# A change to a kernel

A Trainium2 kernel in Tile for eight cores. Each change is traced through the code before it is run; then its result is given, and at the end why.

## The inputs

From the reference program:

~~~python
kernel_name = 'mk_adj_preln_d1_adj_256_335a5b'
_drawn_inputs = setup_float32
def setup_float32(seed: int = 0):
    np.random.seed(seed)
    _w = jnp.asarray
    def _rec_inputs():
        import jax
        import jax.numpy as jnp
        _gk = jax.random.key(0)
        x = -0.000929 + 1 * jax.random.normal(jax.random.fold_in(_gk, 1), (8192, 256), jnp.float32)
        _a = jax.random.bernoulli(jax.random.fold_in(_gk, 2), 0.00390625, (8192, 8192))
        _a = jnp.logical_or(_a, jnp.eye(8192, dtype=bool))
        _af = _a.astype(jnp.float32)
        _af = _af * jax.random.uniform(jax.random.fold_in(_gk, 3), (8192, 8192), jnp.float32, 0.05, 1)
        adj = _af
        return x, adj
    x, adj = _rec_inputs()
    def _L0_gnn_setup():
        import jax, jax.numpy as jnp
        import numpy as np
        N = 4096
        IN = 256
        H = 8
        D = 32
        ALPHA = 0.2
        key = jax.random.key(0)
        ks = jax.random.split(key, 9)
        xav = lambda k, sh: jax.random.normal(k, sh, jnp.float32) * np.float32(np.sqrt(2.0 / (sh[0] + sh[-1])))
        return {'x': jax.random.normal(ks[0], (N, IN), jnp.float32), 'adj_matrix': jax.random.uniform(ks[1], (N, N), jnp.float32), 'W': xav(ks[2], (H * D, IN)), 'We': xav(ks[3], (H, 1)), 'be': jnp.zeros((H,), jnp.float32), 'a_src': xav(ks[4], (H, D)), 'a_dst': xav(ks[5], (H, D)), 'Wr': xav(ks[6], (H * D, IN)), 'br': jnp.zeros((H * D,), jnp.float32)}
    _L0_gnn_all = _L0_gnn_setup()
    _L0_gnn_in = {k: v for k, v in _L0_gnn_all.items() if k in ('W', 'We', 'be', 'a_src', 'a_dst', 'Wr', 'br', )}
    del _L0_gnn_all
    return {
        "x": x,
        "adj": adj,
        "L0_gnn_W": _L0_gnn_in["W"],
        "L0_gnn_We": _L0_gnn_in["We"],
        "L0_gnn_be": _L0_gnn_in["be"],
        "L0_gnn_a_src": _L0_gnn_in["a_src"],
        "L0_gnn_a_dst": _L0_gnn_in["a_dst"],
        "L0_gnn_Wr": _L0_gnn_in["Wr"],
        "L0_gnn_br": _L0_gnn_in["br"],
    }
def setup_float32(seed=0):
    import zlib
    import numpy as np
    out = dict(_drawn_inputs(seed))
    spreads = {'L0_gnn_be': (0.0, 0.8), 'L0_gnn_br': (0.0, 0.1)}
    factors = {'L0_gnn_We': 3.947, 'L0_gnn_a_src': 2.776}
    for name, (base, spread) in spreads.items():
        noise = np.random.default_rng([zlib.crc32(name.encode()), seed]).standard_normal(out[name].shape)
        drawn = base * np.exp(spread * noise) if base else spread * noise
        out[name] = jnp.asarray(drawn.astype(out[name].dtype))
    for name, factor in factors.items():
        out[name] = (out[name] * factor).astype(out[name].dtype)
    return out
def setup_inputs():
    return {k: jnp.asarray(v).astype(jnp.bfloat16) for k, v in setup_float32(0).items()}
~~~

## The kernel

This version passes the check below.

~~~python
import collections
import contextlib
import concourse.bass as bass
from concourse import mybir
BF = mybir.dt.bfloat16
F16 = mybir.dt.float16
F32 = mybir.dt.float32
U32 = mybir.dt.uint32
ACT = mybir.ActivationFunctionType
ALU = mybir.AluOpType
AX = mybir.AxisListType
NCORE = 8
N = 8192
R = N // NCORE
NT = R // 128
F = 256
H = 8
D = 32
FH = F + H
TW = FH
PW = F + 2 * H
NP = 32
GQ = 4
HP = NP // GQ
KR = 36
KL = 40
L = 56
KO = L - KR
CG = KR - KO
NS = NP + KR
NFL = 64 + CG + 2
BIG = 1.0e30
FMIN = 1.17549435e-38
def input_shard_spec():
    return {
        "x": (("core_a", "core_b", "hbm"), None),
        "adj": (("core_a", "core_b", "hbm"), None),
    }
def kernel(tc, ins, outs):
    nc = tc.nc
    x, adj = ins["x"], ins["adj"]
    W, We, be = ins["L0_gnn_W"], ins["L0_gnn_We"], ins["L0_gnn_be"]
    a_src, a_dst = ins["L0_gnn_a_src"], ins["L0_gnn_a_dst"]
    Wr, br = ins["L0_gnn_Wr"], ins["L0_gnn_br"]
    out = outs[0]
    groups = [list(range(NCORE))]
    table = nc.dram_tensor("node_table", [N, TW], BF)
    oall = nc.dram_tensor("out_all", [NT, NCORE, 128, F], BF)
    xrd = nc.dram_tensor("residual", [NT, 128, F], F32)
    lbounce = nc.dram_tensor("lbounce", [NT, 128 * NP], F16)
    adjv = adj[:, :].rearrange("(t p) c -> p t c", p=128)
    outer = contextlib.ExitStack()
    es = contextlib.ExitStack()
    with outer, es:
        cst = outer.enter_context(tc.sbuf_pool(name="cst", bufs=1))
        pad = es.enter_context(tc.sbuf_pool(name="pad", bufs=3))
        pc = es.enter_context(tc.sbuf_pool(name="pc", bufs=2))
        pO = es.enter_context(tc.sbuf_pool(name="pO", bufs=1))
        ET = mybir.EngineType
        with tc.manual_schedule(engines={ET.Pool}):
            ident = cst.tile([128, 128], BF, name="ident")
            nc.gpsimd.memset(ident[:], 0.0)
            nc.gpsimd.affine_select(out=ident[:], in_=ident[:], compare_op=ALU.not_equal, fill=1.0, base=0,
                                    pattern=[[-1, 128]], channel_multiplier=1)
            hmask = cst.tile([128, 2, H], BF, name="hmask")
            nc.gpsimd.memset(hmask[:], 1.0)
            nc.gpsimd.affine_select(out=hmask[:], in_=hmask[:], compare_op=ALU.is_ge, fill=0.0, base=0,
                                    pattern=[[128, 2], [-D, H]], channel_multiplier=1)
            nc.gpsimd.affine_select(out=hmask[:], in_=hmask[:], compare_op=ALU.is_ge, fill=0.0, base=D - 1,
                                    pattern=[[-128, 2], [D, H]], channel_multiplier=-1)
            pks = []
            for hf in range(2):
                pk = cst.tile([128, 4096], U32, name=f"pk{hf}")
                nc.gpsimd.iota(pk[:], pattern=[[1024, 4], [1, 8], [8, 128]], base=hf * 4096, channel_multiplier=0)
                pks.append(pk)
        w_f = cst.tile([128, H], F32, name="w_f")
        id16 = cst.tile([128, 128], F16, name="id16")
        wI = cst.tile([128, H, 128], BF, name="wI")
        w_bf = cst.tile([128, H], BF, name="w_bf")
        nc.scalar.dma_start(out=w_bf[:], in_=We[:, :].rearrange("h o -> o h").to_broadcast([128, H]))
        with tc.manual_schedule(engines={ET.Pool}):
            nc.gpsimd.tensor_copy(w_f[:], w_bf[:])
            nc.gpsimd.tensor_copy(id16[:], ident[:])
            for h in range(H):
                nc.gpsimd.tensor_scalar(wI[:, h, :], ident[:], w_f[:, h:h + 1], None, op0=ALU.mult)
        pcol_i = cst.tile([128, 2], mybir.dt.int32, name="pcol_i")
        nc.gpsimd.iota(pcol_i[:], pattern=[[1, 2]], base=0, channel_multiplier=8)
        pcol = cst.tile([128, 2], F32, name="pcol")
        nc.vector.tensor_copy(pcol[:], pcol_i[:])
        ones1 = cst.tile([1, 128], BF, name="ones1")
        nc.vector.memset(ones1[:], 1.0)
        onec = cst.tile([128, 1], BF, name="onec")
        nc.vector.memset(onec[:], 1.0)
        s_hl = cst.tile([128, NT, 2, H], BF, name="s_hl")
        T = cst.tile([128, NCORE, NT * TW], BF, name="T")
        pD = es.enter_context(tc.sbuf_pool(name="pD", bufs=4))
        early = contextlib.ExitStack()
        pE = early.enter_context(tc.sbuf_pool(name="pE", bufs=8))
        a_early = []
        def load(t, i, pool):
            a_in = pool.tile([128, 2048], BF, name="a_in")
            nc.sync.dma_start(out=a_in[:], in_=adjv[:, t, i * 2048:(i + 1) * 2048])
            return a_in
        lists, gds, jfs, a_next = {}, {}, {}, []
        fl = cst.tile([128, NFL], F32, name="fl")
        nc.gpsimd.memset(fl[:], 0.0)
        def load_piece(t, c):
            a_in = a_next.pop(0) if a_next else pad.tile([128, 1024], BF, name="a_pc")
            nc.sync.dma_start(out=a_in[:], in_=adjv[:, t, c * 1024:(c + 1) * 1024])
            return a_in
        def pack_piece(c, a_in):
            hi = pks[c // 4][:].bitcast(BF).rearrange("p (c two) -> p c two", two=2)[:, :, 1]
            c0 = (c % 4) * 1024
            nc.scalar.activation(hi[:, c0:c0 + 1024], a_in, ACT.Relu)
        def top(s, cands):
            c0 = s % 32 * 128
            nc.vector.max(cands[:, s, :], pks[s // 32][:].bitcast(F32)[:, c0:c0 + 128])
        pend = collections.deque()
        def fill(n):
            for _ in range(min(n, len(pend))):
                pend.popleft()()
        def merge(t, cands):
            sl = pc.tile([128, NP + KL], F32, name="sl", bufs=8)
            res = pc.tile([128, 168], F32, name="res", bufs=1)
            lu = pc.tile([128, NP], U32, name="lu")
            lf = pc.tile([128, NP], F16, name="lf")
            c4 = cands[:].rearrange("p (a b) k -> p a b k", b=2)
            V = nc.vector
            do = pend.append
            do(lambda: V.tensor_tensor(res[:, 0:32], c4[:, :, 0, 0], c4[:, :, 1, 0], op=ALU.min))
            do(lambda: V.tensor_copy(res[:, 32:160].rearrange("p (k s) -> p k s", k=2),
                                     cands[:].rearrange("p s k -> p k s")[:, 1:3, :]))
            do(lambda: V.max(res[:, 160:168], cands[:, :, 3:8]))
            do(lambda: V.tensor_tensor(fl[:, 0:64], fl[:, 0:64], cands[:, :, 7], op=ALU.max))
            do(lambda: V.tensor_tensor(sl[:, 0:NP], c4[:, :, 0, 0], c4[:, :, 1, 0], op=ALU.max))
            def round_max(r):
                return lambda: V.max(sl[:, NP + 8 * r:NP + 8 * r + 8], res[:])
            def round_drop(r):
                return lambda: V.match_replace(res[:], sl[:, NP + 8 * r:NP + 8 * r + 8], res[:], 0.0)
            extra = [
                lambda: V.tensor_scalar(lu[:], sl[:, 0:NP].bitcast(U32), 0x3F9, None, op0=ALU.bitwise_and),
                lambda: V.tensor_copy(lf[:], lu[:]),
                lambda: nc.scalar.dma_start(out=lbounce[t, :].rearrange("(g p s) -> p g s", g=GQ, p=128),
                                            in_=lf[:].rearrange("p (g s) -> p g s", g=GQ)),
            ]
            do(lambda: V.tensor_tensor(fl[:, NFL - 1:NFL], fl[:, NFL - 1:NFL], res[:, 167:168], op=ALU.max))
            for r in range(KL // 8):
                do(round_max(r))
                if r < KL // 8 - 1:
                    if extra:
                        do(extra.pop(0))
                    do(round_drop(r))
            pend.extend(extra)
            if t % 2:
                do(lambda: V.tensor_copy(res[:, 0:KR], sl[:, NP:NS][:, ::-1]))
            do(lambda: V.tensor_tensor(fl[:, 64:65], fl[:, 64:65], sl[:, NP + KR:NP + KR + 1], op=ALU.max))
            if t % 2:
                do(lambda: V.tensor_copy(sl[:, NP:NS], res[:, 0:KR]))
            av = sl[:].bitcast(BF).rearrange("p (k two) -> p k two", two=2)[:, 0:NS, 1]
            lists[t] = (sl, av)
        def gather_rows(idx, n, name, bufs):
            gs = []
            for k0 in range(0, n, n // 2):
                g = pD.tile([128, n // 2, TW], BF, name=name, bufs=bufs)
                for k in range(n // 2):
                    nc.gpsimd.indirect_dma_start(
                        out=g[:, k, :], out_offset=None, in_=table[:, :],
                        in_offset=bass.IndirectOffsetOnAxis(ap=idx[:, k0 + k:k0 + k + 1], axis=0))
                gs.append(g)
            return gs
        def gather_own(idx):
            return gather_rows(idx, KO, "GO", 7)
        def gather_first(sl, av):
            ji = pc.tile([128, KR], U32, name="ji", bufs=8)
            nc.vector.tensor_scalar(ji[:], sl[:, NP:NS].bitcast(U32), 0x1FFF, None, op0=ALU.bitwise_and)
            jf = pc.tile([128, CG], F32, name="jf", bufs=4)
            nc.vector.scalar_tensor_tensor(jf[:], av[:, NP + KO:NS], 0.0, ji[:, KO:KR], op0=ALU.is_gt, op1=ALU.mult)
            return gather_own(ji), jf
        def gather_rest(slB, avB, avA, jfA):
            ji = pc.tile([128, KR], U32, name="ji", bufs=8)
            nc.vector.tensor_scalar(ji[:], slB[:, NP:NS].bitcast(U32), 0x1FFF, None, op0=ALU.bitwise_and)
            jf = pc.tile([128, CG], F32, name="jf", bufs=4)
            nc.vector.scalar_tensor_tensor(jf[:], avB[:, NP:NP + CG], 0.0, ji[:, 0:CG], op0=ALU.is_gt, op1=ALU.mult)
            nc.vector.tensor_tensor(jf[:], jf[:], jfA[:], op=ALU.add)
            idx = pc.tile([128, CG], U32, name="idx", bufs=4)
            nc.vector.tensor_scalar(idx[:], jf[:], float(N - 1), None, op0=ALU.min)
            ov = pc.tile([128, CG], F32, name="ov", bufs=1)
            nc.vector.scalar_tensor_tensor(ov[:], avA[:, NP + KO:NS], 0.0, avB[:, NP:NP + CG], op0=ALU.is_gt, op1=ALU.mult)
            nc.vector.tensor_tensor(fl[:, 65:65 + CG], fl[:, 65:65 + CG], ov[:], op=ALU.max)
            return [gather_rows(idx, CG, "GS", 4), gather_own(ji[:, CG:KR])]
        def finish_prep(t, cands):
            merge(t, cands)
            def gathers():
                u = t // 2
                if t % 2 == 0:
                    g0, jfs[u] = gather_first(*lists[t])
                    gds[u] = [g0]
                else:
                    gds[u] += gather_rest(*lists[t], lists[t - 1][1], jfs[u])
            pend.append(gathers)
        def new_cands():
            return pc.tile([128, 64, 8], F32, name="cands", bufs=1)
        ms = es.enter_context(tc.manual_schedule(engines={ET.DVE, ET.Activation, ET.PE}))
        with tc.sbuf_pool(name="pa", bufs=1) as pa, tc.sbuf_pool(name="pa2", bufs=3) as pa2, \
                tc.psum_pool(name="ppa", bufs=2) as ppa:
            tb = pa.tile([128, NT, TW], BF, name="tb")
            xs = pa.tile([128, NT, F], BF, name="xs")
            xv = x[:, :].rearrange("(t p) f -> p t f", p=128)
            nc.sync.dma_start(out=xs[:, 0:4, :], in_=xv[:, 0:4, :])
            nc.sync.dma_start(out=xs[:, 4:8, :], in_=xv[:, 4:8, :])
            af = pa.tile([128, 2, 2], BF, name="af")
            nc.scalar.dma_start(out=af[:, 0, :], in_=a_dst[:, :].rearrange("(c q) d -> (q d) c", c=2))
            nc.scalar.dma_start(out=af[:, 1, :], in_=a_src[:, :].rearrange("(c q) d -> (q d) c", c=2))
            w_nat = pa.tile([128, 2, F], BF, name="w_nat")
            nc.sync.dma_start(out=w_nat[:], in_=W[:, :].rearrange("(c p) k -> p c k", p=128))
            brow = pa.tile([1, PW + F], BF, name="brow")
            nc.vector.memset(brow[:], 0.0)
            nc.scalar.dma_start(out=brow[:, FH:PW], in_=be[:].unsqueeze(0))
            nc.scalar.dma_start(out=brow[:, PW:PW + F], in_=br[:].unsqueeze(0))
            wr_nat = pa.tile([128, 2, F], BF, name="wr_nat")
            nc.scalar.dma_start(out=wr_nat[:], in_=Wr[:, :].rearrange("(c p) k -> p c k", p=128))
            a_early = [load(i // 4, i % 4, pE) for i in range(8)]
            mv = pa.tile([128, NT, 2], F32, name="mv")
            sd = pa.tile([128, NT], F32, name="sd")
            rs = pa.tile([128, NT], F32, name="rs")
            nb = pa.tile([128, NT], F32, name="nb")
            def stats(ts):
                sts = [pa2.tile([128, 6], F32, name="st", bufs=4) for _ in ts]
                for t, st in zip(ts, sts):
                    nc.vector.bn_stats(st[:], xs[:, t, :])
                for t, st in zip(ts, sts):
                    nc.vector.bn_aggr(mv[:, t, :], st[:])
            def deviation(qs):
                nc.vector.tensor_scalar(sd[:, qs], mv[:, qs, 1], 1e-5, None, op0=ALU.add)
                nc.scalar.activation(sd[:, qs], sd[:, qs], ACT.Sqrt)
            def scales(qs):
                nc.vector.reciprocal(rs[:, qs], sd[:, qs])
                nc.vector.scalar_tensor_tensor(nb[:, qs], mv[:, qs, 0], -1.0, rs[:, qs], op0=ALU.mult, op1=ALU.mult)
            wT = pa.tile([128, 2, PW + F], BF, name="wT")
            def weights(src, off):
                for kc in range(2):
                    pt = ppa.tile([128, 2, 128], BF, name="pt")
                    for oc in range(2):
                        nc.tensor.transpose(pt[:, oc, :], src[:, oc, kc * 128:(kc + 1) * 128], ident[:])
                    nc.vector.tensor_copy(wT[:, kc, off:off + F], pt[:].rearrange("p c k -> p (c k)"))
                    if off == 0:
                        pw = ppa.tile([128, 2 * H], F32, name="psc")
                        for oc in range(2):
                            nc.tensor.matmul(pw[:], w_nat[:, oc, kc * 128:(kc + 1) * 128],
                                             ablk[:, oc, :, :].rearrange("p j h -> p (j h)"),
                                             start=oc == 0, stop=oc == 1)
                        nc.vector.tensor_copy(wT[:, kc, F:F + 2 * H], pw[:])
            yT = pa.tile([128, NT, 2, 128], BF, name="yT")
            tabv = table[:, :].rearrange("(r p t) c -> r p t c", r=NCORE, p=128)
            HT = NT // 2
            incs, pts, phs = [], {}, {}
            pieces = collections.deque((t, c) for t in range(2) for c in range(8))
            early_cands = new_cands()
            segs = collections.deque(range(64))
            def early_pack():
                if pieces:
                    t, c = pieces.popleft()
                    pack_piece(c, a_early[4 * t + c // 2][:, c % 2 * 1024:c % 2 * 1024 + 1024])
            def early_top(n):
                for _ in range(min(n, len(segs))):
                    top(segs.popleft(), early_cands)
            def scaled_rows(t):
                y = pa2.tile([128, F], BF, name="y")
                nc.vector.tensor_scalar(y[:], xs[:, t, :], rs[:, t:t + 1], nb[:, t:t + 1], op0=ALU.mult, op1=ALU.add)
                pts[t] = ppa.tile([128, 2, 128], BF, name="pt")
                for kc in range(2):
                    nc.tensor.transpose(pts[t][:, kc, :], y[:, kc * 128:(kc + 1) * 128], ident[:])
            def project(t):
                nc.vector.tensor_scalar(yT[:, t, :, :], pts.pop(t)[:], 0.0, None, op0=ALU.max)
                ph = ppa.tile([128, F], F32, name="ph")
                psc = ppa.tile([128, 2 * H], F32, name="psc")
                phs[t] = ph, psc
                for kc in range(2):
                    nc.tensor.matmul(ph[:], yT[:, t, kc, :], wT[:, kc, 0:F], start=kc == 0, stop=kc == 1)
                for kc in range(2):
                    nc.tensor.matmul(psc[:], yT[:, t, kc, :], wT[:, kc, F:PW], start=kc == 0, stop=False)
                nc.tensor.matmul(psc[:], ones1[:], brow[:, F:PW], start=False, stop=True)
            def rows_out(t):
                ph, psc = phs.pop(t)
                nc.scalar.copy(tb[:, t, 0:F], ph[:])
                nc.vector.tensor_scalar(tb[:, t, F:FH].bitcast(F16), psc[:, 0:H], -6.0e4, 6.0e4, op0=ALU.max, op1=ALU.min)
                nc.vector.tensor_copy(s_hl[:, t, 0, :], psc[:, H:2 * H])
                early_top(1)
                nc.vector.tensor_tensor(s_hl[:, t, 1, :], psc[:, H:2 * H], s_hl[:, t, 0, :], op=ALU.subtract)
                if t % HT == HT - 1:
                    incs.append(cc.remote_dma_broadcast_einops(
                        tabv[:, :, t + 1 - HT:t + 1, :].rearrange("r p t c -> r p (t c)"),
                        tb[:, t + 1 - HT:t + 1, :].rearrange("p t c -> p (t c)"),
                        remote_sem=rv, repeat="R p f -> S R p f"))
            lo, hi = slice(0, 4), slice(4, 8)
            stats(range(4))
            deviation(lo)
            stats(range(4, 8))
            deviation(hi)
            ablk = pa.tile([128, 2, 2, H], BF, name="ablk")
            for j in range(2):
                nc.vector.tensor_tensor(ablk[:, :, j, :], hmask[:], af[:, j, :].unsqueeze(2).to_broadcast([128, 2, H]),
                                        op=ALU.mult)
            weights(w_nat, 0)
            scales(lo)
            scales(hi)
            scaled_rows(0)
            scaled_rows(1)
            early_pack()
            with tc.collective(replica_groups=groups, shared_outs=[table[:, :]], sems=1) as cc:
                (rv,) = cc.sems
                for t in range(NT):
                    project(t)
                    if t + 2 < NT:
                        scaled_rows(t + 2)
                    early_top(1)
                    if t > 0:
                        rows_out(t - 1)
                    early_top(1)
                    early_pack()
                rows_out(NT - 1)
                cc.wait_inc(rv, sum(incs), acquire=[table[:, :]])
            early_top(2)
            weights(wr_nat, PW)
            xq = pa.tile([128, NT, F], F32, name="xq")
            a_next += [pad.tile([128, 1024], BF, name="a_pc") for _ in range(3)]
            for t in range(NT):
                pr = ppa.tile([128, F], F32, name="ph")
                for kc in range(2):
                    nc.tensor.matmul(pr[:], yT[:, t, kc, :], wT[:, kc, PW:PW + F], start=kc == 0, stop=False)
                nc.tensor.matmul(pr[:], ident[:], xs[:, t, :], start=False, stop=False)
                nc.tensor.matmul(pr[:], ones1[:], brow[:, PW:PW + F], start=False, stop=True)
                nc.scalar.copy(xq[:, t, :], pr[:])
            nc.scalar.dma_start(out=xrd[:, :, :].rearrange("t p f -> p t f"), in_=xq[:])
            for a_in in a_next:
                nc.scalar.copy(a_in[:, 0:1], xq[:, NT - 1, 0:1])
        early_top(64)
        finish_prep(0, early_cands)
        for _ in range(4):
            early_pack()
        fill(5)
        early_cands = new_cands()
        segs += range(64)
        while pend:
            fill(1)
            early_top(1)
            if len(segs) % 8 == 0:
                early_pack()
        while segs:
            early_top(1)
            if len(segs) % 8 == 0:
                early_pack()
        finish_prep(1, early_cands)
        fill(5)
        early.close()
        SPLIT = ((0, NP), (NP, NS))
        def empty_slots(t):
            mk = pc.tile([128, NS], BF, name="mk")
            nc.vector.tensor_scalar(mk[:], lists[t][1], 0.0, -BIG, op0=ALU.is_le, op1=ALU.mult)
            return mk
        def score0(t, b, mk):
            av = lists[t][1]
            k0, k1 = SPLIT[b]
            n = k1 - k0
            zp = psZ.tile([128, n, H], F32, name=f"zp{b}")
            nc.tensor.matmul(zp[:], ident[:], mk[:, k0:k1].unsqueeze(2).to_broadcast([128, n, H]), start=True, stop=False)
            for q in range(2):
                nc.tensor.matmul(zp[:], ident[:], s_hl[:, t, q, :].unsqueeze(1).to_broadcast([128, n, H]),
                                 start=False, stop=False)
            for h in range(H):
                nc.tensor.matmul(zp[:, :, h], wI[:, h, :], av[:, k0:k1], start=False, stop=False)
            return zp
        def add_target(zp, run):
            g, n, z0 = run
            b = int(z0 >= NP)
            k = z0 - SPLIT[b][0]
            nc.tensor.matmul(zp[:, k:k + n, :], id16[:], g[:, 0:n, F:FH].bitcast(F16), start=False,
                             stop=z0 + n == SPLIT[b][1])
        def onehot_masks(t, hf):
            n = 128 * NP // 2
            bc = pB.tile([128, n], F16, name="bc")
            nc.sync.dma_start(out=bc[:], in_=lbounce[t, hf * n:(hf + 1) * n].unsqueeze(0).to_broadcast([128, n]))
            oh = pB.tile([128, 2, n], BF, name="oh")
            for b in range(2):
                nc.vector.tensor_scalar(oh[:, b, :], bc[:], pcol[:, b:b + 1], None, op0=ALU.is_equal)
            return oh
        FIRST_PK = (NT - 2) * GQ + 1
        def onehot_rows(t, oh, g):
            p = t * GQ + g
            if p < FIRST_PK:
                G = pG.tile([128, HP, TW], BF, name="G")[:]
            elif p < FIRST_PK + 6:
                v = pks[(p - FIRST_PK) // 3][:].bitcast(BF)
                k0 = (p - FIRST_PK) % 3 * HP * TW
                G = v[:, k0:k0 + HP * TW].rearrange("p (s c) -> p s c", c=TW)
            else:
                G = pG.tile([128, HP, TW], BF, name="G")[:]
            ohv = oh[:].rearrange("p b (g e s) -> p b g e s", g=GQ // 2, s=HP)
            for s2 in range(HP // 2):
                pg = psG.tile([128, 2, 512], F32, name="pg")
                for q in range(2):
                    s = 2 * s2 + q
                    for b in range(2):
                        blk = 2 * (g * HP + s) + b
                        nc.tensor.matmul(pg[:, q, 0:TW], ohv[:, b, g % (GQ // 2), :, s],
                                         T[:, blk // NT, (blk % NT) * TW:(blk % NT + 1) * TW],
                                         start=b == 0, stop=b == 1)
                nc.scalar.copy(G[:, 2 * s2:2 * s2 + 2, :], pg[:, :, 0:TW])
            return G
        def new_z():
            return pc.tile([128, NS, H], F32, name="z", bufs=1)
        def leaky(z, zp, b):
            k0, k1 = SPLIT[b]
            nc.vector.tensor_tensor(z[:, k0:k1, :], z[:, k0:k1, :], zp[:], op=ALU.max)
        def scaled(z, zp, b):
            k0, k1 = SPLIT[b]
            nc.scalar.activation(z[:, k0:k1, :], zp[:], ACT.Copy, scale=0.2)
        def exps(z, P2, k0, k1, nm, l2):
            nc.vector.tensor_reduce(nm, z[:, k0:k1, :].rearrange("p k h -> p h k"), axis=AX.X, op=ALU.max, negate=True)
            for h in range(H):
                nc.scalar.activation(P2[:, k0:k1, h, :], z[:, k0:k1, h].unsqueeze(2).to_broadcast([128, k1 - k0, 2]),
                                     ACT.Exp, bias=nm[:, h:h + 1], accum_out=l2[:, h:h + 1])
        def new_weights():
            P2 = pc.tile([128, NS, H, 2], BF, name="P2")
            nm = pc.tile([128, 2, H], F32, name="nm", bufs=3)
            l2 = pc.tile([128, 2, H], F32, name="l2", bufs=3)
            return P2, nm, l2
        def weigh(P2, acc, run, shared, first=0, end=NS, later=False):
            g, n, z0 = run
            p2 = P2[:, z0:z0 + n, :, :]
            if shared is None:
                dst = g
            else:
                dst = shared
            v = lambda ap: ap[:, 0:n, 0:F].rearrange("p k (h d two) -> p k h d two", h=H, two=2)
            nc.vector.tensor_tensor(v(dst[:]), v(g[:]), p2.unsqueeze(3).to_broadcast([128, n, H, D // 2, 2]), op=ALU.mult)
            def add():
                for k in range(n):
                    nc.tensor.matmul(acc, ident[:], dst[:, k, 0:F], start=z0 + k == first, stop=z0 + k == end - 1)
            if later:
                return add
            add()
        def joint(nm, l2):
            nM = pc.tile([128, H], F32, name="nM", bufs=1)
            cw = pc.tile([128, 2, H], F32, name="cw")
            lc = pc.tile([128, 2, H], F32, name="lc", bufs=1)
            ls = pc.tile([128, H], F32, name="ls", bufs=1)
            two = lambda v: v[:].unsqueeze(1).to_broadcast([128, 2, H])
            return [
                lambda: nc.vector.tensor_tensor(nM[:], nm[:, 0, :], nm[:, 1, :], op=ALU.min),
                lambda: nc.vector.tensor_tensor(cw[:], two(nM), nm[:], op=ALU.subtract),
                lambda: nc.scalar.activation(cw[:], cw[:], ACT.Exp),
                lambda: nc.vector.tensor_tensor(lc[:], l2[:], cw[:], op=ALU.mult),
                lambda: nc.vector.tensor_tensor(ls[:], lc[:, 0, :], lc[:, 1, :], op=ALU.add),
                lambda: nc.vector.reciprocal(ls[:], ls[:]),
                lambda: nc.vector.tensor_tensor(cw[:], cw[:], two(ls), op=ALU.mult),
            ], cw
        def by_head(dst, acc, w):
            nc.vector.scalar_tensor_tensor(dst.rearrange("p (h d) -> p h d", h=H),
                                           acc.rearrange("p (h d) -> p h d", h=H), 2.0,
                                           w.unsqueeze(2).to_broadcast([128, H, D]), op0=ALU.mult, op1=ALU.mult)
        def normalize(t, accs, xr, l2, cw=None):
            o1 = pO.tile([128, F], F32, name="o1")
            if cw is None:
                rl = pc.tile([128, H], F32, name="rl")
                nc.vector.reciprocal(rl[:], l2[:, 0, :])
                by_head(o1[:], accs[0], rl[:])
            else:
                by_head(o1[:], accs[0], cw[:, 0, :])
                nc.vector.tensor_tensor(xr[:], xr[:], o1[:], op=ALU.add)
                by_head(o1[:], accs[1], cw[:, 1, :])
            ot = pO.tile([128, F], BF, name="ot", bufs=2)
            nc.vector.tensor_tensor(ot[:], o1[:], xr[:], op=ALU.add)
            with tc.collective(replica_groups=groups, shared_outs=[oall[t, :, :, :]], sems=1) as cc:
                (rv,) = cc.sems
                inc = cc.remote_dma_broadcast_einops(oall[t, :, :, :], ot[:], remote_sem=rv, repeat="R p f -> S R p f")
                cc.wait_inc(rv, inc, acquire=[oall[t, :, :, :]])
        def store(t, queue=nc.sync):
            queue.dma_start(out=out[:, :].rearrange("(r t p) f -> t r p f", r=NCORE, p=128)[t, :, :, :],
                              in_=oall[t, :, :, :])
        pG = es.enter_context(tc.sbuf_pool(name="pG", bufs=9))
        pB = es.enter_context(tc.sbuf_pool(name="pB", bufs=2))
        psG = es.enter_context(tc.psum_pool(name="psG", bufs=2))
        psA = es.enter_context(tc.psum_pool(name="psA", bufs=2))
        psZ = es.enter_context(tc.psum_pool(name="psZ", bufs=1))
        def first_rows(t):
            ohs = [onehot_masks(t, 0), onehot_masks(t, 1)]
            return [onehot_rows(t, ohs[g * 2 // GQ], g) for g in range(GQ)]
        def load_T(r):
            nc.sync.dma_start(out=T[:, r, :], in_=table[r * R:(r + 1) * R, :].rearrange("(p t) c -> p (t c)", p=128))
        todo = [(t, i) for t in range(2, NT) for i in range(4)]
        loads = collections.deque()
        state = {"load": 0, "pack": 0, "top": 0}
        def next_load():
            k = state["load"]
            if k < 2 * len(todo):
                loads.append(load_piece(todo[k // 2][0], k % 8))
                state["load"] += 1
        def next_pack():
            k = state["pack"]
            if k < 2 * len(todo):
                pack_piece(k % 8, loads.popleft()[:])
                state["pack"] += 1
                next_load()
        def next_top():
            k = state["top"]
            if k < len(todo):
                t, i = todo[k]
                if i == 0:
                    fill(5)
                    state["cands"] = new_cands()
                for q in range(16):
                    top(16 * i + q, state["cands"])
                    fill(1)
                state["top"] += 1
                next_pack()
                next_pack()
                if i == 3:
                    finish_prep(t, state["cands"])
        for _ in range(3):
            next_load()
        for i in range(6):
            next_pack()
            load_T(i)
        load_T(6)
        load_T(7)
        for i in range(4):
            next_top()
        fill(len(pend))
        mk = empty_slots(0)
        zps = [score0(0, b, mk) for b in range(2)]
        G = {0: first_rows(0)}
        row_queue = collections.deque((t, g) for t in range(1, NT) for g in range(GQ))
        halves = {}
        def produce(n):
            ps = [row_queue.popleft() for _ in range(n)]
            for t, g in ps:
                if g % (GQ // 2) == 0:
                    halves[t, g * 2 // GQ] = onehot_masks(t, g * 2 // GQ)
            for t, g in ps:
                G.setdefault(t, []).append(onehot_rows(t, halves[t, g * 2 // GQ], g))
        for i in range(4):
            next_top()
        fill(len(pend))
        own = ((KO // 2, KO // 2, CG // 2, CG // 2), (CG // 2, CG // 2, KO // 2, KO // 2))
        def slots(t):
            far = gds[t // 2][t % 2] + gds[t // 2][t % 2 + 1]
            return [(g, HP, HP * i) for i, g in enumerate(G[t])] + [(g, n, NP + z0) for g, n, z0 in zip(far, own[t % 2], (0, own[t % 2][0], 2 * own[t % 2][0], KR - own[t % 2][3]))]
        runs = slots(0)
        for run in runs:
            add_target(zps[int(run[2] >= NP)], run)
        z = new_z()
        for b in range(2):
            scaled(z, zps[b], b)
            leaky(z, zps[b], b)
        wts = new_weights()
        exps(z, wts[0], 0, NS, wts[1][:, 0, :], wts[2][:, 0, :])
        mk = empty_slots(1)
        zps = [score0(1, b, mk) for b in range(2)]
        prev = None
        quota = [4, 4, 3, 3, 2, 0, 0, 0]
        def open_tile(t):
            xr = pO.tile([128, F], F32, name="xr", bufs=2)
            nc.sync.dma_start(out=xr[:], in_=xrd[t, :, :])
            if t > 1:
                store(t - 2)
            return xr, psA.tile([128, 2, F], F32, name="acc")
        for t in range(NT - 3):
            xr, acc = open_tile(t)
            apart = [runs[i - GQ][0] if t % 2 == 0 and i >= GQ + 2 else None for i in range(len(runs))]
            P2 = wts[0]
            w = lambda i: weigh(P2, acc[:, 0, :], runs[i], apart[i])
            tops = quota[t]
            most = 2
            if t == NT - 4:
                most = 3
                while tops > 0:
                    next_top()
                    tops -= 1
            produce(3)
            if tops > 0:
                next_top()
            fill(most)
            w(0)
            produce(1)
            nruns = slots(t + 1)
            fill(most)
            w(1)
            fill(most)
            if prev is not None:
                normalize(*prev)
            if tops > 1:
                next_top()
            fill(most)
            w(2)
            for run in nruns[:GQ]:
                add_target(zps[0], run)
            fill(most)
            w(3)
            fill(most)
            nz = new_z()
            scaled(nz, zps[0], 0)
            for run in nruns[GQ:]:
                add_target(zps[1], run)
            scaled(nz, zps[1], 1)
            if tops > 2:
                next_top()
            fill(most)
            if tops > 3:
                next_top()
            fill(most)
            w(4)
            fill(most)
            if t < 2:
                produce(1)
            w(5)
            leaky(nz, zps[0], 0)
            fill(most - 1)
            leaky(nz, zps[1], 1)
            fill(most - 1)
            prev = (t, [acc[:, 0, :]], xr, wts[2])
            wts = new_weights()
            exps(nz, wts[0], 0, NS, wts[1][:, 0, :], wts[2][:, 0, :])
            fill(most)
            w(6)
            fill(most)
            w(7)
            runs = nruns
            fill(len(pend))
            if t == 4:
                marks = mark(tc, fl, groups, cst)
            mk = empty_slots(t + 2)
            zps = [score0(t + 2, b, mk) for b in range(2)]
        def far_scores(nz, zp, w, parts):
            for run in parts:
                add_target(zp, run)
            scaled(nz, zp, 1)
            leaky(nz, zp, 1)
            exps(nz, w[0], NP, NS, w[1][:, 1, :], w[2][:, 1, :])
        tA, tB, tC = NT - 3, NT - 2, NT - 1
        xr, acc = open_tile(tA)
        P2 = wts[0]
        w = lambda i, later=False: weigh(P2, acc[:, 0, :], runs[i], None, later=later)
        produce(1)
        w(0)
        produce(1)
        w(1)
        produce(1)
        normalize(*prev)
        w(2)
        nruns = slots(tB)
        for run in nruns[:GQ]:
            add_target(zps[0], run)
        nz = new_z()
        scaled(nz, zps[0], 0)
        produce(1)
        w(3)
        w(4)
        w(5)
        adds = [w(6, True), w(7, True)]
        for run in nruns[GQ:]:
            add_target(zps[1], run)
        scaled(nz, zps[1], 1)
        adds.pop(0)()
        adds.pop(0)()
        for b in range(2):
            leaky(nz, zps[b], b)
        prev = (tA, [acc[:, 0, :]], xr, wts[2])
        wts = new_weights()
        exps(nz, wts[0], 0, NS, wts[1][:, 0, :], wts[2][:, 0, :])
        mk = empty_slots(tC)
        zps = [score0(tC, b, mk) for b in range(2)]
        xr, acc = open_tile(tB)
        runs, P2 = nruns, wts[0]
        w = lambda i, later=False: weigh(P2, acc[:, 0, :], runs[i], runs[i - GQ][0] if i >= GQ + 2 else None, later=later)
        produce(1)
        w(0)
        produce(1)
        nruns = slots(tC)
        w(1)
        for run in nruns[:GQ]:
            add_target(zps[0], run)
        normalize(*prev)
        w(2)
        nz = new_z()
        scaled(nz, zps[0], 0)
        w(3)
        w(4)
        wtsB, wts = wts, new_weights()
        leaky(nz, zps[0], 0)
        exps(nz, wts[0], 0, NP, wts[1][:, 0, :], wts[2][:, 0, :])
        w(5)
        w(6)
        w(7)
        prev = (tB, [acc[:, 0, :]], xr, wtsB[2])
        for run in nruns[GQ:]:
            add_target(zps[1], run)
        scaled(nz, zps[1], 1)
        leaky(nz, zps[1], 1)
        exps(nz, wts[0], NP, NS, wts[1][:, 1, :], wts[2][:, 1, :])
        runs = nruns
        xr, acc = open_tile(tC)
        P2, nm, l2 = wts
        last = psG.tile([128, 2, 512], F32, name="pg")
        accs = [acc[:, 0, :], last[:, 0, 0:F]]
        for i in range(GQ):
            weigh(P2, accs[0], runs[i], None, 0, NP)
            if i == 1:
                normalize(*prev)
        steps, cw = joint(nm, l2)
        for i in range(GQ, 8):
            weigh(P2, accs[1], runs[i], None, NP, NS)
            for _ in range(3):
                if steps:
                    steps.pop(0)()
            if i == 6:
                store(NT - 2, nc.scalar)
            if i == 5:
                pf = mark_matmul(tc, marks, onec, psG)
        normalize(tC, accs, xr, l2, cw)
        total = mark_sum(tc, pf, cst)
        store(NT - 1, nc.scalar)
        es.close()
        over = nc.values_load(total[0:1, 0:1], min_val=0, max_val=1 << 20)
        with tc.If(over > 0):
            with tc.sbuf_pool(name="again", bufs=1) as again, tc.psum_pool(name="agp", bufs=1) as agp:
                full = recount(tc, adj, fl, again)
                total2 = mark_sum(tc, mark_matmul(tc, mark(tc, full, groups, again), onec, agp), again)
                over2 = nc.values_load(total2[0:1, 0:1], min_val=0, max_val=1 << 20)
            with tc.If(over2 > 0):
                dense(tc, adj, out, T, ident, id16, wI, s_hl, xrd, groups)
def mark(tc, fl, groups, pool):
    nc = tc.nc
    fm = pool.tile([128, 1], F32, name="fm")
    nc.vector.tensor_reduce(fm[:], fl[:], axis=AX.X, op=ALU.max)
    fb = pool.tile([128, 2], BF, name="fb")
    nc.vector.tensor_scalar(fb[:], fm[:].to_broadcast([128, 2]), FMIN, None, op0=ALU.is_ge)
    fa = pool.tile([128, NCORE, 2], BF, name="fa")
    with tc.collective(replica_groups=groups, shared_outs=[fa[:]], sems=1) as cc:
        (rv,) = cc.sems
        inc = cc.remote_dma_broadcast_einops(fa[:], fb[:], remote_sem=rv, repeat="R p f -> S p R f")
        cc.wait_inc(rv, inc, acquire=[fa[:]])
    return fa
def mark_matmul(tc, fa, onec, psum):
    pf = psum.tile([128, 2, 512], F32, name="pg")
    tc.nc.tensor.matmul(pf[0:1, 0, 0:NCORE], onec[:], fa[:, :, 0], start=True, stop=True)
    return pf
def mark_sum(tc, pf, pool):
    nc = tc.nc
    fs = pool.tile([1, 1], F32, name="fs")
    nc.vector.tensor_reduce(fs[:], pf[0:1, 0, 0:NCORE], axis=AX.X, op=ALU.add)
    fi = pool.tile([1, 1], mybir.dt.int32, name="fi")
    nc.vector.tensor_copy(fi[:], fs[:])
    return fi
def recount(tc, adj, fl, pool):
    nc = tc.nc
    fx = pool.tile([128, NFL], F32, name="fx")
    nc.vector.tensor_copy(fx[:, 64:NFL], fl[:, 64:NFL])
    nc.vector.memset(fx[:, 0:64], 0.0)
    with tc.For_i(0, NT, 1) as i:
        a = pool.tile([128, 64, 128], BF, name="a")
        nc.sync.dma_start(out=a[:].rearrange("p s c -> p (s c)"), in_=adj[bass.ds(i * 128, 128), :])
        nc.vector.tensor_scalar(a[:], a[:], 0.0, None, op0=ALU.is_gt)
        n = pool.tile([128, 64], F32, name="n")
        nc.vector.tensor_reduce(n[:], a[:], axis=AX.X, op=ALU.add)
        nc.vector.scalar_tensor_tensor(fx[:, 0:64], n[:], 8.5, fx[:, 0:64], op0=ALU.is_gt, op1=ALU.max)
    return fx
def dense(tc, adj, out, T, ident, id16, wI, s_hl, xrd, groups):
    nc = tc.nc
    sd = nc.dram_tensor("source_scores", [NT, 128, 2 * H], BF)
    rows = nc.dram_tensor("rows", [NT, 128, F], BF)
    rall = nc.dram_tensor("rows_all", [NCORE, 128, NT * F], BF)
    nc.sync.dma_start(out=sd[:, :, :].rearrange("t p c -> p t c"), in_=s_hl[:].rearrange("p t q h -> p t (q h)"))
    with tc.sbuf_pool(name="big", bufs=1) as big, tc.sbuf_pool(name="sm", bufs=2) as sm:
        with tc.psum_pool(name="dz", bufs=2) as dz, tc.psum_pool(name="dt", bufs=2) as dt, \
                tc.psum_pool(name="da", bufs=2) as da:
            with tc.For_i(0, NT, 1) as i:
                a = big.tile([128, N], BF, name="a")
                nc.sync.dma_start(out=a[:], in_=adj[bass.ds(i * 128, 128), :])
                st = sm.tile([128, 2, H], BF, name="st")
                nc.sync.dma_start(out=st[:], in_=sd[bass.ds(i, 1), :, :].rearrange("o p (q h) -> (o p) q h", q=2))
                xr = sm.tile([128, F], F32, name="xr")
                nc.sync.dma_start(out=xr[:], in_=xrd[bass.ds(i, 1), :, :].rearrange("o p f -> (o p) f"))
                mk = big.tile([128, N], BF, name="mk")
                nc.vector.tensor_scalar(mk[:], a[:], 0.0, -BIG, op0=ALU.is_le, op1=ALU.mult)
                ot = sm.tile([128, F], BF, name="ot")
                for h in range(H):
                    z = big.tile([128, N], F32, name="z")
                    for c in range(N // 512):
                        cs = slice(c * 512, c * 512 + 512)
                        zp = dz.tile([128, 512], F32, name="zp")
                        nc.tensor.matmul(zp[:], ident[:], mk[:, cs], start=True, stop=False)
                        nc.tensor.matmul(zp[:], wI[:, h, :], a[:, cs], start=False, stop=False)
                        for q in range(2):
                            nc.tensor.matmul(zp[:], ident[:], st[:, q, h:h + 1].to_broadcast([128, 512]),
                                             start=False, stop=False)
                        for b in range(4):
                            blk = 4 * c + b
                            k = (blk % NT) * TW + F + h
                            nc.tensor.matmul(zp[:, b * 128:b * 128 + 128],
                                             T[:, blk // NT, k:k + 1].bitcast(F16).to_broadcast([128, 128]), id16[:],
                                             start=False, stop=b == 3)
                        nc.scalar.activation(z[:, cs], zp[:], ACT.Copy, scale=0.2)
                        nc.vector.tensor_tensor(z[:, cs], z[:, cs], zp[:], op=ALU.max)
                    nm = sm.tile([128, 1], F32, name="nm")
                    nc.vector.tensor_reduce(nm[:], z[:], axis=AX.X, op=ALU.max, negate=True)
                    l = sm.tile([128, 1], F32, name="l")
                    P = big.tile([128, N], BF, name="P")
                    nc.scalar.activation(P[:], z[:], ACT.Exp, bias=nm[:], accum_out=l[:])
                    acc = da.tile([128, D], F32, name="acc")
                    for c in range(N // 512):
                        pt = dt.tile([128, 4, 128], BF, name="pt")
                        for b in range(4):
                            nc.tensor.transpose(pt[:, b, :], P[:, (4 * c + b) * 128:(4 * c + b + 1) * 128], ident[:])
                        PT = sm.tile([128, 4, 128], BF, name="PT")
                        nc.scalar.copy(PT[:], pt[:])
                        for b in range(4):
                            blk = 4 * c + b
                            k = (blk % NT) * TW + h * D
                            nc.tensor.matmul(acc[:], PT[:, b, :], T[:, blk // NT, k:k + D],
                                             start=blk == 0, stop=blk == N // 128 - 1)
                    rl = sm.tile([128, 1], F32, name="rl")
                    nc.vector.reciprocal(rl[:], l[:])
                    nc.vector.scalar_tensor_tensor(ot[:, h * D:h * D + D], acc[:], rl[:], xr[:, h * D:h * D + D],
                                                   op0=ALU.mult, op1=ALU.add)
                nc.sync.dma_start(out=rows[bass.ds(i, 1), :, :].rearrange("o p f -> (o p) f"), in_=ot[:])
        every = big.tile([128, NT, F], BF, name="every")
        nc.sync.dma_start(out=every[:], in_=rows[:, :, :].rearrange("t p f -> p t f"))
        with tc.collective(replica_groups=groups, shared_outs=[rall[:, :, :]], sems=1) as cc:
            (rv,) = cc.sems
            inc = cc.remote_dma_broadcast_einops(rall[:, :, :], every[:].rearrange("p t f -> p (t f)"), remote_sem=rv,
                                                 repeat="R p f -> S R p f")
            cc.wait_inc(rv, inc, acquire=[rall[:, :, :]])
        for r in range(NCORE):
            nc.sync.dma_start(out=out[r * R:(r + 1) * R, :].rearrange("(t p) f -> p t f", p=128),
                              in_=rall[r, :, :].rearrange("p (t f) -> p t f", t=NT))
~~~

## The check

Each version is built for the chip and then run in the instruction-level simulator with its race detector on. The run must end, and the outputs must be finite and agree with the reference within bounds. A version can fail by a data race, a semaphore race, a deadlock, NaN or inf, wrong values, a read of memory that it has not written, or a refusal by the build. The simulator fills memory that was never written with NaN and refuses most reads of bytes that still belong to an earlier tile. Tile gives a tile its slot at its first write; tiles of one tag take their slots in the order in which the code first writes them, while other ready work may be reordered; a deadlock over slots is found when the kernel is built.

## Change 1, to the kernel above

~~~diff
--- before.py
+++ after.py
@@ -572,12 +572,12 @@
             w = lambda i: weigh(P2, acc[:, 0, :], runs[i], apart[i])
             tops = quota[t]
             most = 2
+            produce(3)
             if t == NT - 4:
                 most = 3
                 while tops > 0:
                     next_top()
                     tops -= 1
-            produce(3)
             if tops > 0:
                 next_top()
             fill(most)
@@ -611,7 +611,7 @@
             fill(most)
             w(4)
             fill(most)
-            if t < 2:
+            if t < NT - 4:
                 produce(1)
             w(5)
             leaky(nz, zps[0], 0)
@@ -641,39 +641,35 @@
         xr, acc = open_tile(tA)
         P2 = wts[0]
         w = lambda i, later=False: weigh(P2, acc[:, 0, :], runs[i], None, later=later)
-        produce(1)
-        w(0)
-        produce(1)
-        w(1)
-        produce(1)
-        normalize(*prev)
-        w(2)
         nruns = slots(tB)
         for run in nruns[:GQ]:
             add_target(zps[0], run)
+        w(0)
+        w(1)
+        produce(2)
+        normalize(*prev)
         nz = new_z()
         scaled(nz, zps[0], 0)
-        produce(1)
+        w(2)
         w(3)
-        w(4)
-        w(5)
-        adds = [w(6, True), w(7, True)]
         for run in nruns[GQ:]:
             add_target(zps[1], run)
         scaled(nz, zps[1], 1)
-        adds.pop(0)()
-        adds.pop(0)()
+        w(4)
+        w(5)
         for b in range(2):
             leaky(nz, zps[b], b)
-        prev = (tA, [acc[:, 0, :]], xr, wts[2])
-        wts = new_weights()
+        wtsA, wts = wts, new_weights()
         exps(nz, wts[0], 0, NS, wts[1][:, 0, :], wts[2][:, 0, :])
+        produce(1)
+        w(6)
+        w(7)
+        prev = (tA, [acc[:, 0, :]], xr, wtsA[2])
         mk = empty_slots(tC)
         zps = [score0(tC, b, mk) for b in range(2)]
         xr, acc = open_tile(tB)
         runs, P2 = nruns, wts[0]
         w = lambda i, later=False: weigh(P2, acc[:, 0, :], runs[i], runs[i - GQ][0] if i >= GQ + 2 else None, later=later)
-        produce(1)
         w(0)
         produce(1)
         nruns = slots(tC)
@@ -690,12 +686,12 @@
         leaky(nz, zps[0], 0)
         exps(nz, wts[0], 0, NP, wts[1][:, 0, :], wts[2][:, 0, :])
         w(5)
+        for run in nruns[GQ:]:
+            add_target(zps[1], run)
+        scaled(nz, zps[1], 1)
         w(6)
         w(7)
         prev = (tB, [acc[:, 0, :]], xr, wtsB[2])
-        for run in nruns[GQ:]:
-            add_target(zps[1], run)
-        scaled(nz, zps[1], 1)
         leaky(nz, zps[1], 1)
         exps(nz, wts[0], NP, NS, wts[1][:, 1, :], wts[2][:, 1, :])
         runs = nruns
~~~

### Trace

1. The diff, hunk by hunk.
 - Hunk 1: in the main loop `produce(3)` moves above the `if t == NT - 4` block of tops. It touches tags `bc`, `oh`, `pg`, `G` and, for late rows, the bytes of `pks`.
 - Hunk 2: `if t < 2:` becomes `if t < NT - 4:`, so the extra `produce(1)` after `w(4)` also runs at t = 2 and 3. Same tags.
 - Hunk 3, tile tA = 5: `slots(tB)` and the near `add_target` calls move to the top. Production becomes `produce(2)` after `w(1)` and `produce(1)` after `exps`. `w(6)` and `w(7)` follow the new weights, the name `wtsA` appears, and tB loses its first `produce(1)`. It touches `zp0`, `zp1`, `z`, `P2`, `nm`, `l2`, `acc` and the `G` tiles.
 - Hunk 4, tile tB = 6: the far `add_target` calls and `scaled(nz, zps[1], 1)` move before `w(6)` and `w(7)`.

2. Does the row queue still balance? `row_queue` holds 7 × 4 = 28 entries, p = 4 to 31. The loop takes 3 + 1 + 1 for t = 0..3 and 3 + 1 for t = 4, so 24. tA takes 2 + 1 and tB takes 1: 28 in all. `slots(tB)` needs rows up to p = 27, and the loop ends having produced exactly p = 27. `slots(tC)` runs after p = 31. No pop of an empty queue and no short list in `slots`.

3. At t = 4, does the earlier `produce(3)` overwrite `pks` while tops still read it? `FIRST_PK` is 6 × 4 + 1 = 25. The three rows are p = 24, 25, 26; then p = 27 comes from the `produce(1)`. Rows 25 to 27 give `(p - FIRST_PK) // 3` = 0, so `pks[0]`. Before t = 4, 8 + 4 + 4 + 3 + 3 = 22 of 24 tops have run, leaving i = 2 and 3 of row tile 7. Those read `top(16 * i + q, ...)`, s = 32 to 63, hence `pks[s // 32]` = `pks[1]`. Packs: 6 at first and two per top reach 48 after 21 tops, so none remains. The move therefore writes only `pks[0]`, whose last tops are already behind it in the code. Rows 28 to 30 go to `pks[1]` in tA, after all tops.

4. The `G` slots. `pG` has `bufs=9`, and `onehot_rows` takes one `G` tile per row for p = 0 to 24, then one for p = 31. Tile p therefore needs a slot freed by the oldest tile still held, which is p − 9 when nine are live. A tile is last used by its `w(i)`: the DVE product in place, then the PE matmuls in `add()`. For even t, `apart` makes `w(6)` and `w(7)` reuse the tiles of runs 2 and 3.
 - t = 0: rows 4, 5, 6, then 7, then 8. Nine tiles, 0 to 8, all in fresh slots.
 - t = 1: rows 9, 10, 11 replace 0, 1, 2; row 12 replaces 3; all belong to tile 0, finished with `w(7)`. Row 13, after `w(4)`, replaces 4 = G[1][0], weighed in `w(0)`.
 - t = 2: rows 14, 15, 16 replace 5, 6, 7 of tile 1. Row 17 comes after `w(0)` and replaces 8 = G[2][0]. Row 18 is the new one from hunk 2; it comes after `w(4)` and replaces 9 = G[2][1], done in `w(1)`.
 - t = 3: the next rows are 19, 20, 21. Row 19 replaces 10 and row 20 replaces 11, both of tile 2. Row 21 needs 12.

5. Is tile 12 free at that point? p = 12 is t = 3, g = 0, so it is `runs[0]` of this very iteration. Its last users are in `w(0)`, and the code has `produce(3)` before `w(0)`. Live at row 21 are 12 to 15 (G[3]), 16 to 19 (G[4]) and 20: exactly nine tiles in nine slots. In the version before, t = 3 started at row 18, since t = 2 made only four rows; rows 18 to 20 replaced 9 to 11, and row 21 came after `w(0)`. So the count differs because of hunk 2.

6. Can the engines get round it? The first write of tile 21 is `nc.scalar.copy(G[:, 2 * s2:2 * s2 + 2, :], pg[:, :, 0:TW])` on ScalarE. It waits for the release of tile 12, which includes the identity matmuls of `w(0)`. The code holds DVE, Activation and PE inside `tc.manual_schedule(engines={ET.DVE, ET.Activation, ET.PE})`, so these stand in code order. On TensorE, row 21 has HP // 2 = 4 `pg` tiles before the `w(0)` matmuls. `psG` has `bufs=2`: the third `pg` of row 21 needs the first to be read by the ScalarE copy.

7. The cycle closes: the copy of row 21 waits for `w(0)`'s matmuls; those are behind the third `pg` matmul on TensorE; that matmul waits for the same copy. `manual_schedule` keeps PE in code order, so TensorE cannot take `w(0)` early. Packs on ScalarE behind the copy are held too. No other tile of the nine can free first: 13 to 15 need later `w` calls, and 16 to 20 belong to later tiles.

8. Even without row 21 there is a second case. Row 22 is made by the `produce(1)` after `w(0)` and needs 13 = G[3][1], weighed by `w(1)`, which follows. It has the same shape.

9. The remaining hunks. In tA, `zps` was scored at the end of t = 4, so near `add_target` has its start matmul. `new_z` comes after the previous `exps`. `wts[2]` is kept as `wtsA[2]` for tile 5, and `P2` still names the old weights, so `w(6)` and `w(7)` read the right ones; `P2` has two slots. `nm` and `l2` have three. In tB, the far targets are read before `w(6)` and `w(7)` of tile 6, which write the rows of `runs[2]` and `runs[3]`, not `nruns`. Row 31 takes a `G` slot long freed. No fault appears here.

10. Weighing: the slot cycle at t = 3 does not depend on timing, since the counts and the in-order engines fix it. The queue balance, the `pks` reuse and the tail close. The forecast is a deadlock over the slots of `G`, found when the kernel is built.

Verdict before the run: it deadlocks (chance of passing: 4 in 100).

### Result

The version deadlocked.

~~~text
concourse.bass_interp.DeadlockException: Deadlock detected!
Tile a_pc_2902 (needed by I-2903, InstDMACopy from kernel.py::109) is waiting for a slot of tag 'a_pc' (without tag= or offset=, a tile's tag is its name) of pool 'pad' (bufs=3); all of that tag's slots are held by a_pc_2638, a_pc_2686, a_pc_2689.
Tile G_2860 (needed by I-2866, InstTensorCopy from kernel.py::408) is waiting for a slot of tag 'G' (without tag= or offset=, a tile's tag is its name) of pool 'pG' (bufs=9); all of that tag's slots are held by G_2062, G_2218, G_2467, G_2492, G_2517, G_2574, G_2707, G_2810, G_2835.
Tile pg_2873 (needed by I-2874, InstMatmult from kernel.py::405) is waiting for a slot of tag 'pg' (without tag= or offset=, a tile's tag is its name) of pool 'psG' (bufs=2); all of that tag's slots are held by pg_2861, pg_2867.
Tile xr_3657 (needed by I-3658, InstDMACopy from kernel.py::564) is waiting for a slot of tag 'xr' (without tag= or offset=, a tile's tag is its name) of pool 'pO' (bufs=2); all of that tag's slots are held by xr_2801, xr_3221.
Tile GO_3031 (needed by I-3034, InstDMACopy from kernel.py::166) is waiting for a slot of tag 'GO' (without tag= or offset=, a tile's tag is its name) of pool 'pD' (bufs=7); all of that tag's slots are held by GO_1381, GO_1412, GO_1854, GO_1885, GO_2365, GO_2396, GO_3000.
If the tiles on a line above must be live at the same time, raise bufs= for their tag or give some of them another tag.
Core 0, ins I-2872, InstTensorCopy from kernel.py::408 deadlocked waiting for instruction I-2866, InstTensorCopy from kernel.py::408 to start in instruction I-2872
Core 0, ins I-2875, InstMatmult from kernel.py::405 deadlocked waiting for instruction I-2874, InstMatmult from kernel.py::405 to start in instruction I-2875
Core 0, ins I-2876, InstMatmult from kernel.py::405 deadlocked waiting for instruction I-2875, InstMatmult from kernel.py::405 to start in instruction I-2876
[cut]
~~~

## Trying a fix

Steps 5 to 7 found it: `G_2860` is row 21, its nine holders `G_2062` to `G_2835` are rows 12 to 20, and `pg_2873` is row 21's third `pg` tile. Rows 21 and 22, the latter from step 8, must follow `w(0)` and `w(1)`.

~~~diff
--- before.py
+++ after.py
@@ -573,5 +573,5 @@
             tops = quota[t]
             most = 2
-            produce(3)
+            produce(2 if t == NT - 5 else 3)
             if t == NT - 4:
                 most = 3
@@ -613,5 +613,5 @@
             fill(most)
             if t < NT - 4:
-                produce(1)
+                produce(2 if t == NT - 5 else 1)
             w(5)
             leaky(nz, zps[0], 0)
~~~

At t = 3, rows 19 and 20 replace 10 and 11, row 21 follows `w(0)` and replaces 12, and rows 22 and 23 follow `w(4)` and replace 13 and 14. The total stays 28, and t = 4 still starts at row 24. Rows 22 and 23 share one `oh` half, so two slots suffice. The main risk is a second slot fault in the reordered tail; the counts of `P2`, `z`, `acc` and `GO` speak against one. Chance of passing: 88 in 100.

The patched version passed the check.

The run confirms that the slots of `G` no longer deadlock and that the tail passes; the patched version was not run on a chip. The patch cures the fault. It gives up making row 21 in the early block at t = 3, and row 22 moves from after `w(0)` to after `w(4)`, later than its slot requires. By the slot count, right after `w(1)` would also serve. No run tested one hunk alone.

## Why change 1 failed

A row's new `G` tile may be asked for only when the last reader of the tile whose slot it takes is ahead of it in the fixed engine order. The rule comes from `bufs=9` of `pG`, the code order that `manual_schedule` keeps, and `bufs=2` of `psG`: a row needs four `pg` tiles, so its third holds every later matmul until the row's first copy has run. Before the change, t = 2 stopped at row 17, so t = 3 began one row lower, and row 21 came after `w(0)`.

On a chip. The build stops while the instructions are being ordered, so no program exists and nothing reaches a chip.

The trace in hindsight. Steps 5 to 7 decided it and hold: they give the live count, the tile that must be freed, and the order on TensorE that closes the cycle. The stalls on `a_pc`, `xr` and `GO` likely follow from it.

Step 8 named a second slot case, row 22 before `w(1)`. The patched version does not have it, since row 22 is made after `w(4)` there. The queue balance of step 2 and the `pks` reuse of step 3 keep their totals in the patched version, and the tail of step 9 is unchanged in it; it passed.

To carry over. When a change makes tiles of a rotating tag earlier, number them and check, at each iteration, that the tile whose slot is needed has its last reader ahead of the new write in the fixed engine order. Include any matmul stuck behind the PSUM tiles that feed that write. A last reader that comes later in the code closes a cycle only if it is itself held, directly or through other engines, by the new write.
